# A change to a kernel

A Trainium2 kernel in raw Bass. Each change is traced through the code before it is run; then its result is given, and at the end why.

## The inputs

From the reference program:

~~~python
kernel_name = 'mk_adj_preln_d4_adj_64_ae8ba7'
~~~

The reference program's inputs, by name, type and shape:

~~~text
x: float32 [8192, 64]
adj: float32 [8192, 8192]
L0_gnn_W: float32 [2, 128, 64]
L1_gnn_t: float32 [1]
L2_gnn_W0: float32 [64, 64]
L2_gnn_b0: float32 [64]
L2_gnn_W1: float32 [64, 64]
L2_gnn_b1: float32 [64]
L2_gnn_W2: float32 [64, 64]
L2_gnn_b2: float32 [64]
L3_gnn_W: float32 [64, 64]
~~~

## The kernel

This version passes the check below. Parts that the changes do not touch are left out, as marked.

~~~python
from contextlib import ExitStack
import concourse.bass as bass
from concourse import mybir
F32 = mybir.dt.float32
I32 = mybir.dt.int32
ALU = mybir.AluOpType
ACT = mybir.ActivationFunctionType
AX = mybir.AxisListType.X
P = 128
D = 64
SW = 1024
NT = SW // P
NQ = 4
BANK = 512
NI = SW // BANK
SWEEPS = 7
EPS = 1e-5
F_CONST, B_CONST, R_CONST = 1.0, 0.1, 0.01
TINY = 1.1754944e-38
RSQRT_GUESS = float(0x5F3759DF)
TURNED = (1, 2)
BY_SQUARE = (4, 5, 6)
RING = 8
SQUARE = 32
def strip_of(k, s, T):
    return s if k in (1, 3, 5) else (T - 1) - s
def first_sweep(T, unit, post, turn):
    def block(kind, s, u, units=range(NQ)):
        for q in units:
            unit(kind, 1, s, u, q)
# ... lines 31 to 59 left out
HELD = (0, 1, 2, 3, 7)
def between(T, k, unit, post, turn):
    def some(d, units):
        for q in units:
            unit("diag", k, d, d, q)
    some(T - 3, (0,))
    post(k, T - 1)
    some(T - 3, (1, 2, 3))
    some(T - 2, (0, 1))
    some(T - 1, range(NQ))
    if k == 1:
        turn(2, 0)
    some(T - 2, (2, 3))
    post(k + 1, 0)
    some(T - 4, range(NQ))
def middle_sweep(T, k, unit, post, turn, degrees):
    for s in range(1, T):
        for u in range(s):
            for q in range(NQ):
                unit("shared", k, s, u, q)
                if s > 1 and u == 0 and q == 0:
                    post(k, s - 1)
                    if k == 2:
                        turn(2, s)
            if u == 0 and s == 1 and k == 2:
                turn(2, 1)
            if u == 0 and 3 <= s < T - 1:
                for q in range(NQ):
                    unit("diag", k, s - 3, s - 3, q)
        if k == 3 and s == 1:
            degrees()
def last_sweeps(T, unit, post):
    def block(kind, s, u, units=range(NQ)):
        for q in units:
            unit(kind, 6, s, u, q)
    block("shared", 1, 0)
    for s in range(2, T):
        block("shared", s, 0, (0,))
        post(6, s - 1)
        block("shared", s, 0, (1, 2, 3))
        for n in range(1, s):
            block("shared", s, n)
            if n == s - 1:
                block("diag", s - 2, s - 2)
            if s < T - 1 or n < s - 2:
                block("lower", n - 1, s - 1)
    block("lower", T - 4, T - 2, (0,))
    post(6, T - 1)
    block("lower", T - 4, T - 2, (1, 2, 3))
    block("lower", T - 3, T - 2)
    block("diag", T - 2, T - 2, (0, 1))
    block("lower", 0, T - 1)
# ... lines 112 to 118 left out
def graph_layers(nc, x, adj, wpairs, bias, eye, same, out):
    NTILES = x.shape[1]
    T = NTILES // NT
    assert adj.shape[0] == T * T * NQ and T == 8
    def strip(k, s):
        return strip_of(k, s, T)
    def nothing(*_):
        pass
    units = []
# ... lines 128 to 135 left out
    unit_no = {key: n for n, key in enumerate(units)}
    assert len(unit_no) == len(units)
    def done(key):
        return unit_no[key] + 1
    def block_done(kind, k, s, u):
        return done((kind, k, s, u, NQ - 1))
    def is_kept(key):
        return key[0] == "own" and key[2] in HELD
    loads = [key for key in units if not (key[0] == "diag" and key[1] == 1 and key[2] in HELD)]
    ring_loads = [key for key in loads if not is_kept(key)]
    ring_no = {key: n for n, key in enumerate(ring_loads)}
    kept_no = {key: n for n, key in enumerate(key for key in loads if is_kept(key))}
    def is_summed(key):
        kind, k, s, u, q = key
        return (k == 1 and (kind == "own" or kind == "shared" or (kind == "alone" and s > 0))
                or (kind, k, s) == ("shared", 2, T - 1))
    def is_squared(key):
        kind, k = key[:2]
        return (kind == "shared" and 3 <= k <= 6) or (kind == "diag" and k + 1 in BY_SQUARE)
    def only_squared(key):
        return is_squared(key) and not (key[0] == "shared" and key[1] in (3, 6))
    square_no = {key: n for n, key in enumerate(key for key in units if is_squared(key))}
    squares = list(square_no)
    eye_no = {key: n for n, key in enumerate(
        key for key in units if key[0] == "diag" and key[1] == 6)}
    folds = [key[:4] for key in units if key[4] == NQ - 1 and key[0] in ("diag", "lower")]
    fold_no = {key: n for n, key in enumerate(folds)}
    opened = [key[:4] for key in units if key[4] == 0 and key[0] in ("diag", "lower")]
    bank_of = {}
    for n, key in enumerate(opened):
        kind, k, s, u = key
# ... lines 167 to 173 left out
    for key in opened:
        before_in_bank[key] = in_bank.get(bank_of[key])
        in_bank[bank_of[key]] = key
    def kept_before(k, s):
        return (T - 1) * (k - 1) + s
    def strips_before(k, s):
        return T * (k - 1) + s
    def turns_before(k, s):
        return (T - 1) - s if k == 1 else T + s
    with ExitStack() as ctx:
        def sb(name, shape, dt=F32):
            return ctx.enter_context(nc.sbuf_tensor(name, shape, dt))
        def ps(name, shape):
            return ctx.enter_context(nc.psum_tensor(name, shape, F32))
        def sem(name):
            return ctx.enter_context(nc.semaphore(name))
        ring = sb("ring", [P, RING, 2, SW])
        extra = sb("extra", [P, NQ, 2, SW])
        vecs = sb("vecs", [P, NTILES, 2, D])
        resid = sb("resid", [P, NTILES, D])
        partial = sb("partial", [P, 2, T, BANK])
        row_sums = sb("row_sums", [P, 2, SW])
        row_fold = sb("row_fold", [P, SW])
        scratch = sb("scratch", [P, 3, BANK])
        sum_sb = sb("sum_sb", [P, BANK])
# ... lines 199 to 202 left out
        degree = sb("degree", [P, NTILES])
# ... lines 204 to 206 left out
        x_shift = dinv
# ... lines 208 to 212 left out
        weights = sb("weights", [P, SWEEPS + 2, P])
        bias_sb = sb("bias_sb", [P, 3, D])
        ident = sb("ident", [P, P])
# ... lines 216 to 218 left out
        turn_ps = ps("turn_ps", [P, BANK])
        post_ps = ps("post_ps", [P, BANK])
        banks = [sum_ps[0][:, :], sum_ps[1][:, :], shared_ps[0][:, 0, :], shared_ps[0][:, 1, :]]
        NW = 4
        x_loaded = [sem("x_loaded_first"), sem("x_loaded_second"), sem("x_loaded_rest")]
        w_loaded = sem("w_loaded")
        ring_landed = [sem(f"ring_landed{c}") for c in range(RING)]
        extra_landed = [sem(f"extra_landed{q}") for q in range(NQ)]
        unit_done = sem("unit_done")
        squared = sem("squared")
        eye_added = sem("eye_added")
        vec_ready = sem("vec_ready")
# ... lines 231 to 235 left out
        rows_added = sem("rows_added")
        rows_folded = sem("rows_folded")
# ... lines 238 to 240 left out
        deg_copied = sem("deg_copied")
# ... lines 242 to 246 left out
        turn_copied = sem("turn_copied")
# ... lines 248 to 251 left out
        out_stored = sem("out_stored")
        def after(eng, sem, count):
            if count > 0:
                eng.wait_ge(sem, count)
        def slot_of(key):
            kind, k, s, u, q = key
            if kind == "diag" and k == 1 and s in HELD:
                key = ("own", 1, s, s, q)
            if is_kept(key):
                return extra[:, q], extra_landed[q], 16 * (kept_no[key] // NQ + 1)
            n = ring_no[key]
            return ring[:, n % RING], ring_landed[n % RING], 16 * (n // RING + 1)
        def square_slot(key):
            return extra[:, square_no[key] % NQ]
        rows_at = {}
        rows_of = [[] for _ in range(T + 1)]
        for key in units:
# ... lines 269 to 277 left out
        block = ctx.enter_context(nc.Block())
        @block.sync
        def _(sp):
            first = slice((T - 1) * NT, T * NT)
            sp.dma_start(resid[:, first, :], x[:, first, :]).then_inc(x_loaded[0], 16)
            def wait_for_slot(last):
                if is_kept(last):
                    sp.wait_ge(unit_done, done(("diag", 1, last[2], last[2], last[4])))
                elif only_squared(last):
                    sp.wait_ge(squared, square_no[last] + 1)
                else:
                    sp.wait_ge(unit_done, done(last))
                if last in rows_at:
                    sp.wait_ge(rows_added, rows_at[last])
            for key in loads:
                kind, k, s, u, q = key
                row, col = (s, u) if k == 1 else (strip(k, s), strip(k, u))
                slot, landed, _ = slot_of(key)
                if is_kept(key):
                    if kept_no[key] >= NQ:
                        wait_for_slot(list(kept_no)[kept_no[key] - NQ])
                elif ring_no[key] >= RING:
                    wait_for_slot(ring_loads[ring_no[key] - RING])
                sp.dma_start(slot.rearrange("p b i -> p (b i)"),
                             adj[(row * T + col) * NQ + q]).then_inc(landed, 16)
        @block.gpsimd
        def _(pool):
            pool.wait_ge(w_loaded, 16 * NW)
            for key in eye_no:
                q = key[4]
                slot, landed, count = slot_of(key)
                pool.wait_ge(landed, count)
                for b in range(2):
                    cols = slice((2 * q + b) * P, (2 * q + b + 1) * P)
                    nc.gpsimd.tensor_tensor(slot[:, b, cols], slot[:, b, cols], ident[:, :],
                                            ALU.add).then_inc(eye_added, 1)
        @block.scalar
        def _(act):
            for n, (lo, hi) in enumerate(((T - 2, T - 1), (0, T - 2))):
                act.dma_start(resid[:, lo * NT:hi * NT, :], x[:, lo * NT:hi * NT, :]).then_inc(
                    x_loaded[n + 1], 16)
            def load_constants():
                act.dma_start(ident[:, :], eye).then_inc(w_loaded, 16)
                act.dma_start(weights[:, :, :], wpairs).then_inc(w_loaded, 16)
                act.dma_start(same_row[:, :], same).then_inc(w_loaded, 16)
                act.dma_start(bias_sb[:, :, :], bias).then_inc(w_loaded, 16)
            def by_tile(n, func, done_sem, to, **how):
                for t in range((T - 1 - n) * NT, (T - n) * NT):
                    col = {name: v[:, t:t + 1] for name, v in how.items()}
                    last = nc.scalar.activation(to(t), resid[:, t, :], func, **col)
                last.then_inc(done_sem, 1)
            def add_up(n):
                if n < 3:
                    act.wait_ge(x_loaded[n], 16)
                by_tile(n, ACT.Copy, x_summed, lambda t: unused[:, t, :], accum_out=x_sum)
            def copy_turned(k, s):
                to = partial[:, 0, s, :] if k == 1 else turned_sb[:, :]
                act.wait_ge(turned, turns_before(k, s) + 1)
                if k == 2:
                    after(act, post_done, strips_before(k, s))
                nc.scalar.activation(to, turn_ps[:, :], ACT.Copy).then_inc(turn_copied, 1)
            add_up(1)
            for n in range(1, T):
                if n + 1 < T:
                    add_up(n + 1)
                act.wait_ge(mean_ready, n)
                by_tile(n, ACT.Square, x_squared, lambda t: unused_2[t], bias=neg_mean, accum_out=x_dev)
                act.wait_ge(scale_ready, n)
                by_tile(n, ACT.Relu, vec_ready, lambda t: vecs[:, t, 0, :], bias=x_shift,
                        scale=x_scale)
                if n == 1:
                    load_constants()
                else:
                    copy_turned(1, T + 1 - n)
            def keep(s):
                act.wait_ge(unit_done, block_done("shared", 1, s, s - 1))
                nc.scalar.activation(partial[:, 1, s, :], shared_ps[s % 2][:, 1, :],
                                     ACT.Copy).then_inc(partial_kept, 1)
            def take_sum(s):
                act.wait_ge(unit_done, block_done("own", 1, s, s))
                after(act, post_done, s)
                nc.scalar.activation(sum_sb[:, :], shared_ps[s % 2][:, 0, :],
                                     ACT.Copy).then_inc(sum_copied, 1)
            def post(k, s):
                i = strip(k, s)
                z = post_ps[:, :].rearrange("p (t d) -> p t d", d=D)
                act.wait_ge(post_done, strips_before(k, s) + 1)
                if k == 2:
                    after(act, resid_kept, s)
                for h in range(2):
                    half = slice(h * NT // 2, (h + 1) * NT // 2)
                    tiles = slice(i * NT + half.start, i * NT + half.stop)
                    if k == 1:
                        nc.scalar.activation(vecs[:, tiles, 1, :], z[:, half], ACT.Tanh).then_inc(
                            vec_ready if h else vec_begun, 1)
                    else:
                        nc.scalar.activation(new_x[:, half, :], z[:, half], ACT.Tanh).then_inc(
                            tanh_ready, 1)
            copy_turned(1, 1)
# ... lines 377 to 383 left out
                copy_turned(2, s)
                post(2, s)
            for key in squares:
                m = square_no[key]
                slot, landed, count = slot_of(key)
                act.wait_ge(landed, count)
                act.wait_ge(unit_done, done(squares[m - NQ]) if m >= NQ else
                            block_done("diag", 1, T - 1, T - 1))
                nc.scalar.activation(square_slot(key), slot, ACT.Square).then_inc(squared, 1)
            for s in range(T):
                tiles = slice(strip(7, s) * NT, (strip(7, s) + 1) * NT)
                act.wait_ge(vec_ready, strips_before(SWEEPS + 1, s) + 1)
                act.dma_start(out[:, tiles, :], resid[:, tiles, :]).then_inc(out_stored, 16)
            act.wait_ge(out_stored, 16 * T)
        @block.tensor
        def _(pe):
            waited = {}
            def upto(sem, count):
                if count > waited.get(sem.name, 0):
                    waited[sem.name] = count
                    pe.wait_ge(sem, count)
            def vectors_of(k, col, q):
                if k == 1:
                    upto(vec_ready, T - col)
                    return
                p = [strip(k - 1, s) for s in range(T)].index(col)
                if q < NQ // 2:
                    upto(vec_begun, strips_before(k - 1, p) + 1)
                else:
                    upto(vec_ready, strips_before(k, p) + 1)
            def shared(k, s, u, q):
                key = ("shared", k, s, u, q)
                col = strip(k, u)
                to = shared_ps[s % 2]
                opens, closes = (u, q) == (0, 0), (u, q) == (s - 1, NQ - 1)
                slot, landed, count = slot_of(key)
                if opens and s > 2:
                    upto(partial_kept, kept_before(k, s - 2))
                elif opens and k > 1:
                    upto(partial_kept, kept_before(k - 1, T - 2 if s == 2 else T - 1))
                    upto(folded, fold_no["diag", k - 1, T - 1, T - 1] + 1)
                if opens and k == 1:
                    upto(sum_copied, s - 1)
                elif opens and (k, s) == (2, 1):
                    upto(sum_copied, T)
                vectors_of(k, col, q)
                vectors_of(k + 1, col, q)
                if only_squared(key):
                    upto(squared, square_no[key] + 1)
                else:
                    pe.wait_ge(landed, count)
                    if is_squared(key):
                        upto(squared, square_no[key] + 1)
                direct = square_slot(key) if only_squared(key) else slot
                srcs = ((direct, square_slot(key)) if k == 3 else
                        (square_slot(key), slot) if k == 6 else (direct, direct))
                for b in range(2):
                    for g in range(2):
                        first = opens and b == 0 and not (g == 0 and k == 1 and s == 1)
                        for i in range(NI):
                            last = nc.tensor.matmul(
                                to[i * D:(i + 1) * D, g, :],
                                vecs[:, col * NT + 2 * q + b, (k - 1 + g) % 2, :],
                                srcs[g][:, b, i * BANK:(i + 1) * BANK], start=first,
                                stop=closes and b == 1 and not (g == 0 and k == 1),
                                skip_group_check=True)
                last.then_inc(unit_done, 1)
            def single(key, k, bank, col, opens, closes):
                q = key[4]
                slot, landed, count = slot_of(key)
                vectors_of(k, col, q)
                if only_squared(key):
                    upto(squared, square_no[key] + 1)
                    slot = square_slot(key)
                elif key in eye_no:
                    upto(eye_added, 2 * eye_no[key] + 2)
                elif not (key[0] == "diag" and key[1] == 1 and key[2] in HELD):
                    pe.wait_ge(landed, count)
                for b in range(2):
                    for i in range(NI):
                        last = nc.tensor.matmul(
                            bank[i * D:(i + 1) * D, :], vecs[:, col * NT + 2 * q + b, (k - 1) % 2, :],
                            slot[:, b, i * BANK:(i + 1) * BANK], start=opens and b == 0,
                            stop=closes and b == 1, skip_group_check=True)
                last.then_inc(unit_done, 1)
            at = [0]
            def unit(kind, k, s, u, q):
                key = (kind, k, s, u, q)
                assert unit_no[key] == at[0]
                at[0] += 1
                if kind == "shared":
                    shared(k, s, u, q)
                elif kind in ("alone", "own"):
                    opens = s < 2 and (u, q) == (T - 1, 0)
                    single(key, 1, shared_ps[s % 2][:, 0, :], u, opens,
                           kind == "own" and q == NQ - 1)
                else:
                    if q == 0:
                        before = before_in_bank[key[:4]]
                        if before is not None:
                            upto(folded, fold_no[before] + 1)
                        if bank_of[key[:4]] >= 2:
                            upto(partial_kept, kept_before(k, T - 2))
                            if k == 1:
                                upto(sum_copied, T - 1)
                    single(key, k + 1, banks[bank_of[key[:4]]], strip(k, u), q == 0, q == NQ - 1)
            def turn(k, s):
                i = strip(k, s)
                n = turns_before(k, s)
                if n == 0:
                    pe.wait_ge(w_loaded, 16 * NW)
                vectors_of(k, i, 0)
                vectors_of(k, i, NQ - 1)
                upto(turn_copied, n)
                for t in range(NT // 2):
                    for c in range(2):
                        last = nc.tensor.matmul(
                            turn_ps[c * D:(c + 1) * D, t * P:(t + 1) * P],
                            vecs[:, i * NT + c * NT // 2 + t, (k - 1) % 2, :], ident[:, :],
                            start=True, stop=True)
                last.then_inc(turned, 1)
            def degrees():
                pe.wait_ge(rows_parted, T + 2)
                upto(turn_copied, 2 * T)
                nc.tensor.matmul(turn_ps[:, 0:T * SW // SQUARE], same_row[:, :],
                                 row_parts[:, 0:T, :].rearrange("p s c -> p (s c)"),
                                 start=True, stop=True).then_inc(deg_done, 1)
            def post(k, s):
                i = strip(k, s)
                src = sum_sb[:, :]
                if k == 1:
                    upto(sum_copied, s + 1)
                elif k == 7 or s == 0:
                    src = partial[:, (k - 1) % 2, i, :]
                    upto(folded, 1 + max(fold_no[key] for key in folds
                                         if key[1] == k - 1 and strip(k - 1, key[2]) == i))
                else:
                    upto(sum_ready, kept_before(k, s) - (T - 1))
                if k in TURNED:
                    upto(turn_copied, turns_before(k, s) + 1)
                upto(vec_ready, T + strips_before(k, s))
                terms = [(src, weights[:, k - 1, :])]
                if k in TURNED:
                    turned_rows = partial[:, 0, s, :] if k == 1 else turned_sb[:, :]
                    terms.append((turned_rows, weights[:, SWEEPS + k - 1, :]))
                to = post_ps[:, :].rearrange("p (c t d) -> p t c d", c=2, d=D)
                for t in range(NT // 2):
                    for n, (rows, w) in enumerate(terms):
                        last = nc.tensor.matmul(to[:, t], rows[:, t * P:(t + 1) * P], w,
                                                start=n == 0, stop=n == len(terms) - 1,
                                                skip_group_check=True)
                last.then_inc(post_done, 1)
            first_sweep(T, unit, post, turn)
            between(T, 1, unit, post, turn)
# ... lines 538 to 542 left out
        def _(dve):
            n_steps = [0]
            def then(ins):
                n_steps[0] += 1
                ins.then_inc(step, 1)
                dve.wait_ge(step, n_steps[0])
# ... lines 549 to 564 left out
            def norm(src, dst, half, dones, scale=None):
                total, mean, var, t, y = (small[:, c, half] for c in range(5))
                c1, c2 = cen[:, half, :], cen2[:, half, :]
                n = half.stop - half.start
                then(nc.vector.reduce_sum(total, src, AX))
                then(nc.vector.tensor_scalar(mean, total, 1.0 / D, None, ALU.mult))
                then(nc.vector.tensor_tensor(c1, src, spread(mean, n), ALU.subtract))
                then(nc.vector.tensor_tensor(c2, c1, c1, ALU.mult))
                then(nc.vector.reduce_sum(total, c2, AX))
                then(nc.vector.tensor_scalar(var, total, 1.0 / D, EPS, ALU.mult, ALU.add))
                rsqrt(y, var, t)
                if scale is not None:
                    then(nc.vector.tensor_tensor(y, y, scale, ALU.mult))
                for part, to, done_sem in ends(dst, half, dones):
                    y = small[:, 4, part]
                    nc.vector.scalar_tensor_tensor(
                        out=to, in0=cen[:, part, :], scalar=0.0, in1=spread(y, n // len(dones)),
                        op0=ALU.max, op1=ALU.mult).then_inc(done_sem, 1)
            KEPT = {2: 0, 3: T, 6: 2 * T}
            def post(k, s):
                i = strip(k, s)
                strip_tiles = slice(i * NT, (i + 1) * NT)
                x_strip = resid[:, strip_tiles, :]
                z = post_ps[:, :].rearrange("p (t d) -> p t d", d=D)
                if k != 2:
                    dve.wait_ge(post_done, strips_before(k, s) + 1)
                dve.wait_ge(vec_ready, strips_before(k + 1, s))
                if k in KEPT:
                    after(dve, resid_kept, KEPT[k] + s)
                if k == 7:
                    if s == 0:
                        dve.wait_ge(resid_kept, 3 * T)
                    then(nc.vector.tensor_tensor(cen[:, :, :], z, spread(dinv[:, strip_tiles]),
                                                 ALU.mult))
                    nc.vector.tensor_tensor(x_strip, x_strip, cen[:, :, :],
                                            ALU.add).then_inc(vec_ready, 1)
                elif s == T - 1:
                    update(k, s, slice(0, NT), z, (vec_begun, vec_ready))
                else:
                    update(k, s, slice(0, NT // 2), z, (vec_begun,))
                    update(k, s, slice(NT // 2, NT), z, (vec_ready,))
                if k in KEPT:
                    nc.vector.tensor_copy(x_strip, new_x[:, :, :]).then_inc(resid_kept, 1)
            def update(k, s, half, z, dones):
                n = half.stop - half.start
                first = strip(k, s) * NT
                tiles = slice(first + half.start, first + half.stop)
                x_i, h_i = resid[:, tiles, :], vecs[:, tiles, 0, :]
                m = n // len(dones)
                v_next = [vecs[:, first + half.start + c * m:first + half.start + (c + 1) * m,
                               k % 2, :] for c in range(len(dones))]
                new, c1, c2 = new_x[:, half, :], cen[:, half, :], cen2[:, half, :]
                z_all, z = z, z[:, half]
                if k == 2:
                    dve.wait_ge(tanh_ready, 2 * s + half.stop // (NT // 2))
                    then(nc.vector.tensor_tensor(new, new, x_i, ALU.add))
                    norm(new, v_next, half, dones)
# ... lines 622 to 641 left out
            def fold(kind, k, s, u):
# ... lines 643 to 648 left out
                if (kind, s) == ("diag", 0):
                    nc.vector.tensor_copy(to, bank).then_inc(folded, 1)
                    return
                dve.wait_ge(partial_kept, kept_before(k, s))
                nc.vector.tensor_tensor(to, bank, to, ALU.add).then_inc(folded, 1)
            def take_sum(k, s):
                i = strip(k, s)
                dve.wait_ge(unit_done, block_done("shared", k, s, s - 1))
                dve.wait_ge(post_done, strips_before(k, s))
                dve.wait_ge(folded, fold_no["diag", k - 1, T - 1 - s, T - 1 - s] + 1)
                nc.vector.tensor_tensor(sum_sb[:, :], shared_ps[s % 2][:, 0, :],
                                        partial[:, (k - 1) % 2, i, :], ALU.add).then_inc(sum_ready, 1)
            def keep(k, s):
                nc.vector.tensor_copy(partial[:, k % 2, strip(k, s), :],
                                      shared_ps[s % 2][:, 1, :]).then_inc(partial_kept, 1)
            def add_rows(key):
                of_strip = rows_of[key[2] if key[1] == 1 else T]
# ... lines 666 to 678 left out
            def fold_rows(s):
# ... lines 680 to 689 left out
                if s == T:
                    dve.wait_ge(rows_parted, T + 1)
                    nc.vector.tensor_tensor(row_parts[:, 0, :], row_parts[:, 0, :],
                                            row_parts[:, T, :], ALU.add).then_inc(rows_parted, 1)
            def copy_degrees():
                dve.wait_ge(deg_done, 1)
                squares_of = turn_ps[:, 0:T * SW // SQUARE].rearrange("p (t a) -> p t a", a=P // SQUARE)
                for a in range(P // SQUARE):
                    rows = slice(a * SQUARE, (a + 1) * SQUARE)
                    nc.vector.tensor_copy(degree[rows, :], squares_of[rows, :, a]).then_inc(
                        deg_copied, 1)
            def inverse_roots():
                deg, floor, y, t = (dtmp[:, c, :] for c in range(4))
                dve.wait_ge(deg_copied, P // SQUARE)
                then(nc.vector.tensor_scalar(deg, degree[:, :], 1.0, None, ALU.add))
                then(nc.vector.tensor_scalar(floor, deg, TINY, None, ALU.max))
                rsqrt(y, floor, t)
                then(nc.vector.scalar_tensor_tensor(out=dinv[:, :], in0=deg, scalar=0.0, in1=y,
                                                    op0=ALU.is_gt, op1=ALU.mult))
            def first_norm():
                tiles = slice((T - 1) * NT, T * NT)
                dve.wait_ge(x_loaded[0], 16)
                norm(resid[:, tiles, :], [vecs[:, tiles, 0, :]], slice(0, NT), (vec_ready,))
            def mean(n):
                tiles = slice((T - 1 - n) * NT, (T - n) * NT)
                dve.wait_ge(x_summed, n)
                nc.vector.tensor_scalar(neg_mean[:, tiles], x_sum[:, tiles], -1.0 / D, None,
                                        ALU.mult).then_inc(mean_ready, 1)
# ... lines 718 to 795 left out
def kernel(x, adj, L0_gnn_W, L1_gnn_t, L2_gnn_W0, L2_gnn_b0, L2_gnn_W1, L2_gnn_b1, L2_gnn_W2,
# ... lines 797 to 801 left out
    n = x.shape[0]
    t = n // SW
    a = {}
    a["x_rows"] = np.ascontiguousarray(np.asarray(x).reshape(n // P, P, D).transpose(1, 0, 2))
    a["adj_units"] = np.ascontiguousarray(
        np.asarray(adj).reshape(t, SW, t, NQ, 2, P).transpose(0, 2, 3, 5, 4, 1)).reshape(
            t * t * NQ, P, 2 * SW)
    w0 = np.asarray(L0_gnn_W)
    eye = np.eye(P, dtype=np.float32)
# ... lines 811 to 817 left out
        np.stack([np.asarray(b) for b in (L2_gnn_b0, L2_gnn_b1, L2_gnn_b2)]), (P, 3, D)))
    a["eye"] = eye
    a["same_rows"] = np.tile(eye[:SQUARE, :SQUARE], (P // SQUARE, P // SQUARE))
    nc = bacc.Bacc("TRN2", target_bir_lowering=False, num_devices=1)
    aps = [nc.dram_tensor(name, v.shape, mb.dt.float32, kind="ExternalInput").ap()
           for name, v in a.items()]
    out = nc.dram_tensor("out_rows", a["x_rows"].shape, mb.dt.float32, kind="ExternalOutput").ap()
    graph_layers(nc, *aps, out)
    r = run_bass_kernel_spmd(nc, [a], core_ids=[0])
    rows = r.results[0]["out_rows"]
    return np.ascontiguousarray(rows.transpose(1, 0, 2)).reshape(n, D)
~~~

## The check

Each version is built for the chip and then run in the instruction-level simulator with its race detector on. The run must end, and the outputs must be finite and agree with the reference within bounds. A version can fail by a data race, a semaphore race, a deadlock, NaN or inf, wrong values, a read of memory that it has not written, or a refusal by the build. The simulator fills memory that was never written with NaN and refuses most reads of bytes that still belong to an earlier tile.

## Change 1, to the kernel above

~~~diff
--- before.py
+++ after.py
@@ -20,7 +20,8 @@
 RSQRT_GUESS = float(0x5F3759DF)
 TURNED = (1, 2)
 BY_SQUARE = (4, 5, 6)
-RING = 8
+SLOTS = 13
+TWICE = (3, 6)
 SQUARE = 32
 def strip_of(k, s, T):
     return s if k in (1, 3, 5) else (T - 1) - s
@@ -63,6 +64,8 @@
         for q in units:
             unit("diag", k, d, d, q)
     some(T - 3, (0,))
+    if k in TWICE:
+        unit("again", k, T - 1, T - 2, NQ - 1)
     post(k, T - 1)
     some(T - 3, (1, 2, 3))
     some(T - 2, (0, 1))
@@ -72,11 +75,22 @@
     some(T - 2, (2, 3))
     post(k + 1, 0)
     some(T - 4, range(NQ))
+def twice(unit, k, s, u, q):
+    unit("shared", k, s, u, q)
+    if q > 0:
+        unit("again", k, s, u, q - 1)
+    elif u > 0:
+        unit("again", k, s, u - 1, NQ - 1)
+    elif s > 1:
+        unit("again", k, s - 1, s - 2, NQ - 1)
 def middle_sweep(T, k, unit, post, turn, degrees):
     for s in range(1, T):
         for u in range(s):
             for q in range(NQ):
-                unit("shared", k, s, u, q)
+                if k in TWICE:
+                    twice(unit, k, s, u, q)
+                else:
+                    unit("shared", k, s, u, q)
                 if s > 1 and u == 0 and q == 0:
                     post(k, s - 1)
                     if k == 2:
@@ -91,12 +105,15 @@
 def last_sweeps(T, unit, post):
     def block(kind, s, u, units=range(NQ)):
         for q in units:
-            unit(kind, 6, s, u, q)
+            if kind == "shared":
+                twice(unit, 6, s, u, q)
+            else:
+                unit(kind, 6, s, u, q)
     block("shared", 1, 0)
     for s in range(2, T):
-        block("shared", s, 0, (0,))
+        block("shared", s, 0, (0, 1))
         post(6, s - 1)
-        block("shared", s, 0, (1, 2, 3))
+        block("shared", s, 0, (2, 3))
         for n in range(1, s):
             block("shared", s, n)
             if n == s - 1:
@@ -104,8 +121,10 @@
             if s < T - 1 or n < s - 2:
                 block("lower", n - 1, s - 1)
     block("lower", T - 4, T - 2, (0,))
+    unit("again", 6, T - 1, T - 2, NQ - 1)
+    block("lower", T - 4, T - 2, (1,))
     post(6, T - 1)
-    block("lower", T - 4, T - 2, (1, 2, 3))
+    block("lower", T - 4, T - 2, (2, 3))
     block("lower", T - 3, T - 2)
     block("diag", T - 2, T - 2, (0, 1))
     block("lower", 0, T - 1)
@@ -139,25 +158,36 @@
         return unit_no[key] + 1
     def block_done(kind, k, s, u):
         return done((kind, k, s, u, NQ - 1))
-    def is_kept(key):
-        return key[0] == "own" and key[2] in HELD
-    loads = [key for key in units if not (key[0] == "diag" and key[1] == 1 and key[2] in HELD)]
-    ring_loads = [key for key in loads if not is_kept(key)]
-    ring_no = {key: n for n, key in enumerate(ring_loads)}
-    kept_no = {key: n for n, key in enumerate(key for key in loads if is_kept(key))}
     def is_summed(key):
         kind, k, s, u, q = key
         return (k == 1 and (kind == "own" or kind == "shared" or (kind == "alone" and s > 0))
                 or (kind, k, s) == ("shared", 2, T - 1))
     def is_squared(key):
         kind, k = key[:2]
-        return (kind == "shared" and 3 <= k <= 6) or (kind == "diag" and k + 1 in BY_SQUARE)
-    def only_squared(key):
-        return is_squared(key) and not (key[0] == "shared" and key[1] in (3, 6))
-    square_no = {key: n for n, key in enumerate(key for key in units if is_squared(key))}
-    squares = list(square_no)
+        return kind == "again" or (kind, k) in (("shared", 4), ("shared", 5)) or (
+            kind == "diag" and k + 1 in BY_SQUARE)
+    squares = [key for key in units if is_squared(key)]
+    square_no = {key: n for n, key in enumerate(squares)}
     eye_no = {key: n for n, key in enumerate(
         key for key in units if key[0] == "diag" and key[1] == 6)}
+    def load_of(key):
+        kind, k, s, u, q = key
+        if kind == "again":
+            return ("shared", k, s, u, q)
+        if kind == "diag" and k == 1 and s in HELD:
+            return ("own", 1, s, s, q)
+        return key
+    loads = [key for key in units if load_of(key) == key]
+    last_use = {load_of(key): key for key in units}
+    ROWS = SLOTS - 1
+    free_at = [-SLOTS + n for n in range(SLOTS - 1)] + [done(("diag", 2, T - 4, T - 4, NQ - 1))]
+    slot_no, landing, had_slot, loads_in = {}, {}, {}, [[] for _ in range(SLOTS)]
+    for key in loads:
+        slot_no[key] = c = free_at.index(min(free_at))
+        free_at[c] = done(last_use[key])
+        had_slot[key] = loads_in[c][-1] if loads_in[c] else None
+        loads_in[c].append(key)
+        landing[key] = 16 * len(loads_in[c])
     folds = [key[:4] for key in units if key[4] == NQ - 1 and key[0] in ("diag", "lower")]
     fold_no = {key: n for n, key in enumerate(folds)}
     opened = [key[:4] for key in units if key[4] == 0 and key[0] in ("diag", "lower")]
@@ -174,6 +204,13 @@
     for key in opened:
         before_in_bank[key] = in_bank.get(bank_of[key])
         in_bank[bank_of[key]] = key
+    def roles(kind, k):
+        if k not in TWICE:
+            return (0, 1)
+        return (0,) if (kind == "shared") == (k == 3) else (1,)
+    def role_done(k, g, s):
+        return max(block_done(kind, k, s, s - 1) for kind in ("shared", "again")
+                   if (kind, k, s, s - 1, 0) in unit_no and g in roles(kind, k))
     def kept_before(k, s):
         return (T - 1) * (k - 1) + s
     def strips_before(k, s):
@@ -187,12 +224,11 @@
             return ctx.enter_context(nc.psum_tensor(name, shape, F32))
         def sem(name):
             return ctx.enter_context(nc.semaphore(name))
-        ring = sb("ring", [P, RING, 2, SW])
-        extra = sb("extra", [P, NQ, 2, SW])
-        vecs = sb("vecs", [P, NTILES, 2, D])
+        slots = sb("slots", [P, SLOTS, 2, SW])
+        vecs = sb("vecs", [P, 2, NTILES, D])
         resid = sb("resid", [P, NTILES, D])
         partial = sb("partial", [P, 2, T, BANK])
-        row_sums = sb("row_sums", [P, 2, SW])
+        row_sums = slots[:, ROWS]
         row_fold = sb("row_fold", [P, SW])
         scratch = sb("scratch", [P, 3, BANK])
         sum_sb = sb("sum_sb", [P, BANK])
@@ -219,11 +255,11 @@
         turn_ps = ps("turn_ps", [P, BANK])
         post_ps = ps("post_ps", [P, BANK])
         banks = [sum_ps[0][:, :], sum_ps[1][:, :], shared_ps[0][:, 0, :], shared_ps[0][:, 1, :]]
-        NW = 4
+        NW = 3
         x_loaded = [sem("x_loaded_first"), sem("x_loaded_second"), sem("x_loaded_rest")]
+        eye_loaded = sem("eye_loaded")
         w_loaded = sem("w_loaded")
-        ring_landed = [sem(f"ring_landed{c}") for c in range(RING)]
-        extra_landed = [sem(f"extra_landed{q}") for q in range(NQ)]
+        slot_landed = [sem(f"slot_landed{c}") for c in range(SLOTS)]
         unit_done = sem("unit_done")
         squared = sem("squared")
         eye_added = sem("eye_added")
@@ -254,15 +290,9 @@
             if count > 0:
                 eng.wait_ge(sem, count)
         def slot_of(key):
-            kind, k, s, u, q = key
-            if kind == "diag" and k == 1 and s in HELD:
-                key = ("own", 1, s, s, q)
-            if is_kept(key):
-                return extra[:, q], extra_landed[q], 16 * (kept_no[key] // NQ + 1)
-            n = ring_no[key]
-            return ring[:, n % RING], ring_landed[n % RING], 16 * (n // RING + 1)
-        def square_slot(key):
-            return extra[:, square_no[key] % NQ]
+            key = load_of(key)
+            c = slot_no[key]
+            return slots[:, c], slot_landed[c], landing[key]
         rows_at = {}
         rows_of = [[] for _ in range(T + 1)]
         for key in units:
@@ -280,35 +310,28 @@
         def _(sp):
             first = slice((T - 1) * NT, T * NT)
             sp.dma_start(resid[:, first, :], x[:, first, :]).then_inc(x_loaded[0], 16)
-            def wait_for_slot(last):
-                if is_kept(last):
-                    sp.wait_ge(unit_done, done(("diag", 1, last[2], last[2], last[4])))
-                elif only_squared(last):
-                    sp.wait_ge(squared, square_no[last] + 1)
-                else:
-                    sp.wait_ge(unit_done, done(last))
-                if last in rows_at:
-                    sp.wait_ge(rows_added, rows_at[last])
             for key in loads:
                 kind, k, s, u, q = key
                 row, col = (s, u) if k == 1 else (strip(k, s), strip(k, u))
                 slot, landed, _ = slot_of(key)
-                if is_kept(key):
-                    if kept_no[key] >= NQ:
-                        wait_for_slot(list(kept_no)[kept_no[key] - NQ])
-                elif ring_no[key] >= RING:
-                    wait_for_slot(ring_loads[ring_no[key] - RING])
+                before = had_slot[key]
+                if before is not None:
+                    sp.wait_ge(unit_done, done(last_use[before]))
+                    if before in rows_at:
+                        sp.wait_ge(rows_added, rows_at[before])
+                elif slot_no[key] == ROWS:
+                    sp.wait_ge(rows_folded, T + 1)
                 sp.dma_start(slot.rearrange("p b i -> p (b i)"),
                              adj[(row * T + col) * NQ + q]).then_inc(landed, 16)
         @block.gpsimd
         def _(pool):
-            pool.wait_ge(w_loaded, 16 * NW)
+            pool.wait_ge(eye_loaded, 16)
             for key in eye_no:
                 q = key[4]
                 slot, landed, count = slot_of(key)
                 pool.wait_ge(landed, count)
                 for b in range(2):
-                    cols = slice((2 * q + b) * P, (2 * q + b + 1) * P)
+                    cols = slice(b * BANK + q * P, b * BANK + (q + 1) * P)
                     nc.gpsimd.tensor_tensor(slot[:, b, cols], slot[:, b, cols], ident[:, :],
                                             ALU.add).then_inc(eye_added, 1)
         @block.scalar
@@ -316,8 +339,8 @@
             for n, (lo, hi) in enumerate(((T - 2, T - 1), (0, T - 2))):
                 act.dma_start(resid[:, lo * NT:hi * NT, :], x[:, lo * NT:hi * NT, :]).then_inc(
                     x_loaded[n + 1], 16)
+            act.dma_start(ident[:, :], eye).then_inc(eye_loaded, 16)
             def load_constants():
-                act.dma_start(ident[:, :], eye).then_inc(w_loaded, 16)
                 act.dma_start(weights[:, :, :], wpairs).then_inc(w_loaded, 16)
                 act.dma_start(same_row[:, :], same).then_inc(w_loaded, 16)
                 act.dma_start(bias_sb[:, :, :], bias).then_inc(w_loaded, 16)
@@ -343,7 +366,7 @@
                 act.wait_ge(mean_ready, n)
                 by_tile(n, ACT.Square, x_squared, lambda t: unused_2[t], bias=neg_mean, accum_out=x_dev)
                 act.wait_ge(scale_ready, n)
-                by_tile(n, ACT.Relu, vec_ready, lambda t: vecs[:, t, 0, :], bias=x_shift,
+                by_tile(n, ACT.Relu, vec_ready, lambda t: vecs[:, 0, t, :], bias=x_shift,
                         scale=x_scale)
                 if n == 1:
                     load_constants()
@@ -368,7 +391,7 @@
                     half = slice(h * NT // 2, (h + 1) * NT // 2)
                     tiles = slice(i * NT + half.start, i * NT + half.stop)
                     if k == 1:
-                        nc.scalar.activation(vecs[:, tiles, 1, :], z[:, half], ACT.Tanh).then_inc(
+                        nc.scalar.activation(vecs[:, 1, tiles, :], z[:, half], ACT.Tanh).then_inc(
                             vec_ready if h else vec_begun, 1)
                     else:
                         nc.scalar.activation(new_x[:, half, :], z[:, half], ACT.Tanh).then_inc(
@@ -384,12 +407,12 @@
                 copy_turned(2, s)
                 post(2, s)
             for key in squares:
-                m = square_no[key]
                 slot, landed, count = slot_of(key)
-                act.wait_ge(landed, count)
-                act.wait_ge(unit_done, done(squares[m - NQ]) if m >= NQ else
-                            block_done("diag", 1, T - 1, T - 1))
-                nc.scalar.activation(square_slot(key), slot, ACT.Square).then_inc(squared, 1)
+                if key[0] == "again":
+                    act.wait_ge(unit_done, done(load_of(key)))
+                else:
+                    act.wait_ge(landed, count)
+                nc.scalar.activation(slot, slot, ACT.Square).then_inc(squared, 1)
             for s in range(T):
                 tiles = slice(strip(7, s) * NT, (strip(7, s) + 1) * NT)
                 act.wait_ge(vec_ready, strips_before(SWEEPS + 1, s) + 1)
@@ -411,8 +434,8 @@
                     upto(vec_begun, strips_before(k - 1, p) + 1)
                 else:
                     upto(vec_ready, strips_before(k, p) + 1)
-            def shared(k, s, u, q):
-                key = ("shared", k, s, u, q)
+            def shared(kind, k, s, u, q):
+                key = (kind, k, s, u, q)
                 col = strip(k, u)
                 to = shared_ps[s % 2]
                 opens, closes = (u, q) == (0, 0), (u, q) == (s - 1, NQ - 1)
@@ -426,25 +449,20 @@
                     upto(sum_copied, s - 1)
                 elif opens and (k, s) == (2, 1):
                     upto(sum_copied, T)
-                vectors_of(k, col, q)
-                vectors_of(k + 1, col, q)
-                if only_squared(key):
+                for g in roles(kind, k):
+                    vectors_of(k + g, col, q)
+                if is_squared(key):
                     upto(squared, square_no[key] + 1)
                 else:
                     pe.wait_ge(landed, count)
-                    if is_squared(key):
-                        upto(squared, square_no[key] + 1)
-                direct = square_slot(key) if only_squared(key) else slot
-                srcs = ((direct, square_slot(key)) if k == 3 else
-                        (square_slot(key), slot) if k == 6 else (direct, direct))
                 for b in range(2):
-                    for g in range(2):
+                    for g in roles(kind, k):
                         first = opens and b == 0 and not (g == 0 and k == 1 and s == 1)
                         for i in range(NI):
                             last = nc.tensor.matmul(
                                 to[i * D:(i + 1) * D, g, :],
-                                vecs[:, col * NT + 2 * q + b, (k - 1 + g) % 2, :],
-                                srcs[g][:, b, i * BANK:(i + 1) * BANK], start=first,
+                                vecs[:, (k - 1 + g) % 2, col * NT + 2 * q + b, :],
+                                slot[:, b, i * BANK:(i + 1) * BANK], start=first,
                                 stop=closes and b == 1 and not (g == 0 and k == 1),
                                 skip_group_check=True)
                 last.then_inc(unit_done, 1)
@@ -452,17 +470,16 @@
                 q = key[4]
                 slot, landed, count = slot_of(key)
                 vectors_of(k, col, q)
-                if only_squared(key):
+                if is_squared(key):
                     upto(squared, square_no[key] + 1)
-                    slot = square_slot(key)
                 elif key in eye_no:
                     upto(eye_added, 2 * eye_no[key] + 2)
-                elif not (key[0] == "diag" and key[1] == 1 and key[2] in HELD):
+                elif load_of(key) == key:
                     pe.wait_ge(landed, count)
                 for b in range(2):
                     for i in range(NI):
                         last = nc.tensor.matmul(
-                            bank[i * D:(i + 1) * D, :], vecs[:, col * NT + 2 * q + b, (k - 1) % 2, :],
+                            bank[i * D:(i + 1) * D, :], vecs[:, (k - 1) % 2, col * NT + 2 * q + b, :],
                             slot[:, b, i * BANK:(i + 1) * BANK], start=opens and b == 0,
                             stop=closes and b == 1, skip_group_check=True)
                 last.then_inc(unit_done, 1)
@@ -471,8 +488,8 @@
                 key = (kind, k, s, u, q)
                 assert unit_no[key] == at[0]
                 at[0] += 1
-                if kind == "shared":
-                    shared(k, s, u, q)
+                if kind in ("shared", "again"):
+                    shared(kind, k, s, u, q)
                 elif kind in ("alone", "own"):
                     opens = s < 2 and (u, q) == (T - 1, 0)
                     single(key, 1, shared_ps[s % 2][:, 0, :], u, opens,
@@ -491,16 +508,14 @@
                 i = strip(k, s)
                 n = turns_before(k, s)
                 if n == 0:
-                    pe.wait_ge(w_loaded, 16 * NW)
+                    pe.wait_ge(eye_loaded, 16)
                 vectors_of(k, i, 0)
                 vectors_of(k, i, NQ - 1)
                 upto(turn_copied, n)
                 for t in range(NT // 2):
-                    for c in range(2):
-                        last = nc.tensor.matmul(
-                            turn_ps[c * D:(c + 1) * D, t * P:(t + 1) * P],
-                            vecs[:, i * NT + c * NT // 2 + t, (k - 1) % 2, :], ident[:, :],
-                            start=True, stop=True)
+                    pair = vecs[:, (k - 1) % 2, i * NT + 2 * t:i * NT + 2 * t + 2, :]
+                    last = nc.tensor.transpose(turn_ps[:, t * P:(t + 1) * P],
+                                               pair.rearrange("p c d -> p (c d)"), ident[:, :])
                 last.then_inc(turned, 1)
             def degrees():
                 pe.wait_ge(rows_parted, T + 2)
@@ -526,8 +541,11 @@
                 if k in TURNED:
                     turned_rows = partial[:, 0, s, :] if k == 1 else turned_sb[:, :]
                     terms.append((turned_rows, weights[:, SWEEPS + k - 1, :]))
-                to = post_ps[:, :].rearrange("p (c t d) -> p t c d", c=2, d=D)
+                to = post_ps[:, :].rearrange("p (t i) -> p t i", i=P)
                 for t in range(NT // 2):
+                    if k == 3:
+                        last = nc.tensor.transpose(to[:, t], src[:, t * P:(t + 1) * P], ident[:, :])
+                        continue
                     for n, (rows, w) in enumerate(terms):
                         last = nc.tensor.matmul(to[:, t], rows[:, t * P:(t + 1) * P], w,
                                                 start=n == 0, stop=n == len(terms) - 1,
@@ -609,10 +627,9 @@
                 n = half.stop - half.start
                 first = strip(k, s) * NT
                 tiles = slice(first + half.start, first + half.stop)
-                x_i, h_i = resid[:, tiles, :], vecs[:, tiles, 0, :]
+                x_i, h_i = resid[:, tiles, :], vecs[:, 0, tiles, :]
                 m = n // len(dones)
-                v_next = [vecs[:, first + half.start + c * m:first + half.start + (c + 1) * m,
-                               k % 2, :] for c in range(len(dones))]
+                v_next = [vecs[:, k % 2, first + half.start + c * m:first + half.start + (c + 1) * m, :] for c in range(len(dones))]
                 new, c1, c2 = new_x[:, half, :], cen[:, half, :], cen2[:, half, :]
                 z_all, z = z, z[:, half]
                 if k == 2:
@@ -653,12 +670,13 @@
                 nc.vector.tensor_tensor(to, bank, to, ALU.add).then_inc(folded, 1)
             def take_sum(k, s):
                 i = strip(k, s)
-                dve.wait_ge(unit_done, block_done("shared", k, s, s - 1))
+                dve.wait_ge(unit_done, role_done(k, 0, s))
                 dve.wait_ge(post_done, strips_before(k, s))
                 dve.wait_ge(folded, fold_no["diag", k - 1, T - 1 - s, T - 1 - s] + 1)
                 nc.vector.tensor_tensor(sum_sb[:, :], shared_ps[s % 2][:, 0, :],
                                         partial[:, (k - 1) % 2, i, :], ALU.add).then_inc(sum_ready, 1)
             def keep(k, s):
+                dve.wait_ge(unit_done, role_done(k, 1, s))
                 nc.vector.tensor_copy(partial[:, k % 2, strip(k, s), :],
                                       shared_ps[s % 2][:, 1, :]).then_inc(partial_kept, 1)
             def add_rows(key):
@@ -693,14 +711,17 @@
                                             row_parts[:, T, :], ALU.add).then_inc(rows_parted, 1)
             def copy_degrees():
                 dve.wait_ge(deg_done, 1)
-                squares_of = turn_ps[:, 0:T * SW // SQUARE].rearrange("p (t a) -> p t a", a=P // SQUARE)
+                squares_of = turn_ps[:, 0:T * SW // SQUARE].rearrange(
+                    "p (s c t a) -> p s c t a", s=T, c=2, a=P // SQUARE)
+                to = degree[:, :].rearrange("p (s t c) -> p s c t", s=T, c=2)
                 for a in range(P // SQUARE):
                     rows = slice(a * SQUARE, (a + 1) * SQUARE)
-                    nc.vector.tensor_copy(degree[rows, :], squares_of[rows, :, a]).then_inc(
-                        deg_copied, 1)
+                    for c in range(2):
+                        nc.vector.tensor_copy(to[rows, :, c], squares_of[rows, :, c, :, a]).then_inc(
+                            deg_copied, 1)
             def inverse_roots():
                 deg, floor, y, t = (dtmp[:, c, :] for c in range(4))
-                dve.wait_ge(deg_copied, P // SQUARE)
+                dve.wait_ge(deg_copied, 2 * P // SQUARE)
                 then(nc.vector.tensor_scalar(deg, degree[:, :], 1.0, None, ALU.add))
                 then(nc.vector.tensor_scalar(floor, deg, TINY, None, ALU.max))
                 rsqrt(y, floor, t)
@@ -709,7 +730,7 @@
             def first_norm():
                 tiles = slice((T - 1) * NT, T * NT)
                 dve.wait_ge(x_loaded[0], 16)
-                norm(resid[:, tiles, :], [vecs[:, tiles, 0, :]], slice(0, NT), (vec_ready,))
+                norm(resid[:, tiles, :], [vecs[:, 0, tiles, :]], slice(0, NT), (vec_ready,))
             def mean(n):
                 tiles = slice((T - 1 - n) * NT, (T - n) * NT)
                 dve.wait_ge(x_summed, n)
@@ -802,9 +823,10 @@
     n = x.shape[0]
     t = n // SW
     a = {}
-    a["x_rows"] = np.ascontiguousarray(np.asarray(x).reshape(n // P, P, D).transpose(1, 0, 2))
+    a["x_rows"] = np.ascontiguousarray(
+        np.asarray(x).reshape(t, 2, NQ, P, D).transpose(3, 0, 2, 1, 4)).reshape(P, n // P, D)
     a["adj_units"] = np.ascontiguousarray(
-        np.asarray(adj).reshape(t, SW, t, NQ, 2, P).transpose(0, 2, 3, 5, 4, 1)).reshape(
+        np.asarray(adj).reshape(t, SW, t, 2, NQ, P).transpose(0, 2, 4, 5, 3, 1)).reshape(
             t * t * NQ, P, 2 * SW)
     w0 = np.asarray(L0_gnn_W)
     eye = np.eye(P, dtype=np.float32)
@@ -825,4 +847,5 @@
     graph_layers(nc, *aps, out)
     r = run_bass_kernel_spmd(nc, [a], core_ids=[0])
     rows = r.results[0]["out_rows"]
-    return np.ascontiguousarray(rows.transpose(1, 0, 2)).reshape(n, D)
+    return np.ascontiguousarray(
+        rows.reshape(P, t, NQ, 2, D).transpose(1, 3, 2, 0, 4)).reshape(n, D)
~~~

### Trace

1. The hunks, in order.
- Constants: RING goes, SLOTS = 13 and TWICE = (3, 6) come in.
- `between`, `twice`, `middle_sweep`, `last_sweeps`: new "again" units, one unit behind "shared", for k 3 and 6. `post(6, ...)` moves one unit later.
- Tables: `load_of`, `last_use`, `free_at`, `slot_no`, `had_slot`, `landing`; then `roles`, `role_done`.
- SBUF: `slots` replaces ring, extra and row_sums; `vecs` becomes [P, 2, NTILES, D].
- Semaphores: `eye_loaded` is new, NW 4 to 3, `slot_landed` x13.
- SP: slot waits by last use, `rows_folded` for slot 12. Pool: waits on `eye_loaded`, new columns. ACT: ident DMA first, squares in place.
- PE: role loops, the wait in `turn` changed, transposes in `turn` and in `post` for k = 3.
- DVE: `role_done` waits, degree layout. Host: tile order permuted.

2. Space. Per partition one slot is 2 x 1024 x 4 = 8192 B. Before: 8 + 4 + 1 = 13 such areas; after: 13. `vecs` has the same element count. No growth.

3. Slot choice. The first 12 loads take slots 0 to 11, whose `free_at` values are -13 to -2. Slot 12 starts at `done(("diag", 2, 4, 4, 3))`. Can a load wait for a unit that comes after its own? That needs every slot's occupant to be live at once. Held "own" tiles were limited to NQ = 4 by the old extra buffer. An "again" unit follows its "shared" by one unit, or by a unit or a post at a strip change, so few others are live. Twelve slots exceed that. `before` is the previous occupant, and SP waits on `done(last_use[before])` plus `rows_added`. The slots' landing counts are 16 times the ordinal in the slot, and each reload waits for the last reader, so no two DMAs share a semaphore in flight.

4. Slot 12 aliases `row_sums`. Its first load waits on `rows_folded, T + 1`. The fold bodies are left out; the printed part after `s == T` touches only `row_parts`. The allocation places the first load after diag 2's strip 4, later than the summed ("shared", 2, 7) units. No cycle shows.

5. In-place squares. For shared 3, (1,0,0): PE waits landed and reads raw into g = 0. ACT waits `unit_done` of that unit, then squares the slot. PE's "again" waits `squared`. SP reloads after done(again). For ("shared", 4): ACT waits landed, squares, PE waits `squared`. Does ACT's order block PE? "again" n-1 is issued after shared n, and its square needs only shared n-1. For k = 3, s = 2: shared(2,0,0), again(1,0,3), post(3,1). `squares` follows unit order, so it closes.

6. Roles. `roles("shared", 3)` is (0,), `roles("again", 3)` is (1,), `roles("shared", 6)` is (1,), `roles("again", 6)` is (0,). In k = 6 the sum bank is filled by "again", so `take_sum(6, s)` waits for again(6, s, s-1, 3). At s = 1 that unit comes after shared(2,0,0), and `post(6, 1)` comes after shared(2,0,1) and again(2,0,0). The post thus waits on something already issued. At s = 7, the last "again" stands before `post(6, T - 1)`. Each g has its own bank in `shared_ps`, and start clears only that bank; strips alternate by s % 2. Reopening s waits `partial_kept` of s - 2, and `keep` now waits its own role. The DVE caller is left out; the diff does not alter the order of `take_sum` and `keep`.

7. Layout. The host puts tile 2*q + b at node b*512 + q*128. PE uses `2 * q + b` with adjacency block (q, b) from `reshape(t, SW, t, 2, NQ, P)`, so they agree. Pool's diagonal is `b * BANK + q * P`, the same node. `turn` transposes tiles 2t and 2t+1 to rows c*64 + d, columns t*128, which is node c*512 + t*128: agrees. `post` writes (t, c, d), tile 2t + c. For q < 2 the tiles are 0 to 3, the half that `vec_begun` covers. Degrees: columns (s, c, t, a) go to tile (s, t, c); eight copies match `2 * P // SQUARE` = 8. The output permutation inverts the input one.

8. The k = 3 transpose. `src[:, t*P:(t+1)*P]` is [128, 128] fp32 and the output is a 128-column PSUM slice, legal for TensorE. It equals the old product if weight block 2 is the identity; those host lines are left out. `ident` is covered by the `eye_loaded` wait in the first turn (`n == 0`, k = 1, s = 7), if that turn precedes every other use of ident on PE, as it did before.

9. Who now orders `weights`, `same_row` and `bias_sb`? ACT issues `act.dma_start(weights[:, :, :], wpairs).then_inc(w_loaded, 16)` in `load_constants`. Previously two printed waits named the semaphore: Pool's `pool.wait_ge(w_loaded, 16 * NW)` and PE's in `turn`. The change turns both into `eye_loaded, 16` and adds no `w_loaded` wait anywhere in the diff. Is there one in PE's `post`? Its waits are sum_copied, folded or sum_ready, turn_copied, vec_ready. None names `w_loaded`. It then runs `terms = [(src, weights[:, k - 1, :])]` and the matmul reads it.

10. Could another semaphore carry it? `sum_copied` comes from ACT after `block_done("own", 1, s, s)`, `turn_copied` from ACT after `turned`, `vec_ready` up to T + s from `first_norm` and ACT's Relu and Tanh passes. ACT only issued the DMA; issuing is not completion. The Trainium skill's DMA page ("DMA: Bandwidth & Descriptors") says that only the full completion count shows that the data has landed. The PE lines left out (538 to 542) stand after `between(T, 1, ...)`, which itself calls `post(1, 7)` and `post(2, 0)`, so they come too late. A wait inside a left-out ACT or DVE line could in principle reach PE, but the old code had no need of one and the diff adds none.

11. `degrees` reads `same_row` with waits on `rows_parted` and `turn_copied`, and on the printed lines `bias_sb` used to be ordered through PE's `post_done`. On the printed lines both lose the same edge, the wait in `turn`. `eye_loaded` does not help: it is a separate DMA with its own semaphore.

12. Weighing. The slot reuse, squares, roles and permutation close on printed lines. The fault found is the DMA write of `weights` against PE's first read in `post(1, ...)`: nothing printed orders them. In time the load probably lands long before, so values would likely be right, but the race detector looks for the missing order. The remaining doubt is a wait hidden in the left-out lines. The expected first failure is a data race on `weights` in SBUF.

Verdict before the run: it fails with a data race (chance of passing: 24 in 100).

### Result

The version failed with a data race.

~~~text
RaceCondition: Single-core race (core 0)
READ(weights) without proper synchronization with prior op WRITE(weights) that updates w_loaded to 16, but this READ only waited on w_loaded >= 0. The prior op is SDMA packets on HWDGE queue of Activation (qActDynamicHW) engines 0,1,2,3,4,5,6,7,8,9,10,11,12,13,14,15 (#3 on engine 0).
Prior Instruction I-2637 : ACT DMACopy out=[dt.float32@weights_set:[[1152, 128], [1, 1152]]] in=[dt.float32@w_pairs_set:[[1152, 128], [1, 1152]]] queue=qActDynamicHW mode=Copy oob_is_err=True cce_op=AluOpType.bypass single_packet=False ant_dge_precooked=True  update:S[w_loaded]+=16
Current Instruction I-4242 :  PE Matmult wait:S[turn_copied]>=8 out=[dt.float32@post_ps_set:[[512, 128], [1, 128]]] in=[dt.float32@weights_set:[[1152, 128], [1, 128]], dt.float32@sum_sb_set:[[512, 128], [1, 128]]] start_tensor_calc=True stop_tensor_calc=False tile_size=(128, 128) tile_position=(0, 0) 
~~~

## Trying a fix

Step 9 found it. I-2637 writes `weights` and raises `w_loaded`; I-4242 reads them in PE's `post(1, 0)`, whose `turn_copied` wait is 7 + 1 = 8. PE's `post` must wait for all three constant loads, 16 * 3 = 48, leaving `turn` on `eye_loaded`.

~~~diff
--- before.py
+++ after.py
@@ -527,4 +527,5 @@
                 i = strip(k, s)
                 src = sum_sb[:, :]
+                upto(w_loaded, 16 * NW)
                 if k == 1:
                     upto(sum_copied, s + 1)
~~~

Every PE read of `weights` now follows the full count of 48. `degrees` runs in sweep 3, after the first `post`, so `same_row` is covered by PE order, and readers of `bias_sb` behind `post_done` regain their edge. ACT issues the three loads before the turned copies that this `post` awaits, so no cycle is added. The remaining risk is a second fault in slot reuse, the slot 12 alias or left-out lines that this early race hid. Chance of passing: 84 in 100.

The patched version passed the check.

The run confirms that waiting for all three constant loads removes the reported race and that no other fault shows in the check; the patched version was not run on a chip. The wait cures the fault, not just the message. It holds the first `post` for `same_row` and `bias_sb` too, because they share `w_loaded`. `turn` and Pool keep `eye_loaded`. The other hunks were not tested alone.

## Why change 1 failed

The deciding rule is from the Trainium skill's DMA page: only the full completion count shows that a transfer has landed. Before the change, the wait in `turn` for all four loads, 16 * 4 = 64, came ahead of each `post` in PE's program order and protected PE's reads of `weights`.

On a chip nothing makes the matmul wait for the DMA, so a late load would give wrong values. The load is likely to land early in practice (not run).

The trace in hindsight. Steps 9 and 10 decided it: no printed wait on `w_loaded` remained, and ACT's other semaphores show only that the DMA was issued. The result settles step 10's doubt about a hidden wait.

Step 1 is false in "`post(6, ...)` moves one unit later": for strips s - 1 it moves from after 1 unit to after 4, two of them "again" units, and `post(6, T - 1)` moves by 2.

Step 3 is false in "by one unit": "again" n usually comes three places after "shared" n (two for a sweep's first unit), and up to 11 where diag and lower blocks intervene. Its "few others are live" was therefore a guess.

Steps 4, 6, 8 and 11 (`bias_sb`) leaned on left-out lines. Step 12 is therefore false in "close on printed lines": the roles rest on a DVE caller that is left out, and the slot reuse rests on step 3's guess and on the left-out fold bodies. In the patched version the added wait comes before both further reads of step 11, for `bias_sb` if its readers stand behind `post_done`.

To carry over. When a load is moved to its own semaphore and the waits are renamed with it, list every buffer that the old semaphore still guards and find a full-count wait that orders each one's first reader on each engine, either on that engine or on another engine through a semaphore raised after its wait.
